# Cheaper skipped expert blocks in the second FFN pass (PE and ScalarE), and a deeper gather ring in the final combine

A Trainium2 kernel in raw Bass for eight cores, reviewed for correctness before it was run.

## The reference

~~~python
import numpy as np
import jax
import jax.numpy as jnp
def _softmax(x, axis=-1):
    return jax.nn.softmax(x, axis=axis)
def _gelu(x):
    return jax.nn.gelu(x, approximate=True)
def _silu(x):
    return jax.nn.silu(x)
def _sigmoid(x):
    return jax.nn.sigmoid(x)
def _layernorm(x, axis=-1, eps=1e-5):
    m = jnp.mean(x, axis=axis, keepdims=True)
    v = jnp.var(x, axis=axis, keepdims=True)
    return (x - m) / jnp.sqrt(v + eps)
def _scatter_add(tgt, idx, src, axis=0):
    return tgt.at[idx].add(src)
def _segment_sum(src, seg, n):
    return jax.ops.segment_sum(src, seg, n)
kernel_name = 'mk_macaron_d1_jaxref_1024_676659'
def setup_inputs(seed: int = 0):
    np.random.seed(seed)
    _w = jnp.asarray
    def _L0_attn_setup():
        import jax, jax.numpy as jnp
        import numpy as np
        D_MODEL = 1024
        N_HEADS = 16
        HEAD_DIM = D_MODEL // N_HEADS
        WINDOW = 64
        HALF = WINDOW // 2
        CHUNK = WINDOW
        B, S = (4, 4096)
        key = jax.random.key(seed)
        ks = jax.random.split(key, 6)
        s = 0.02
        D = D_MODEL
        return {'x': jax.random.normal(ks[0], (B, S, D), jnp.float32), 'Wq': jax.random.normal(ks[1], (D, D), jnp.float32) * s, 'bq': jnp.zeros((D,), jnp.float32), 'Wk': jax.random.normal(ks[2], (D, D), jnp.float32) * s, 'bk': jnp.zeros((D,), jnp.float32), 'Wv': jax.random.normal(ks[3], (D, D), jnp.float32) * s, 'bv': jnp.zeros((D,), jnp.float32), 'Wo': jax.random.normal(ks[4], (D, D), jnp.float32) * s, 'bo': jnp.zeros((D,), jnp.float32)}
    _L0_attn_in = _L0_attn_setup()
    def _L0_ffn_setup():
        import jax, jax.numpy as jnp
        import numpy as np
        B, L, D = (2, 2048, 1024)
        E = 15
        H = D * 1
        K = 3
        T = 1.0
        key = jax.random.key(seed)
        ks = jax.random.split(key, 12)
        s = 0.02
        return {'x': jax.random.normal(ks[0], (B, L, D), dtype=jnp.float32), 'router_W': jax.random.normal(ks[1], (D, E), dtype=jnp.float32) * s, 'router_b': jnp.zeros((E,), dtype=jnp.float32), 'sW1': jax.random.normal(ks[2], (D, H), dtype=jnp.float32) * s, 'sb1': jnp.zeros((H,), dtype=jnp.float32), 'sW2': jax.random.normal(ks[3], (H, D), dtype=jnp.float32) * s, 'sb2': jnp.zeros((D,), dtype=jnp.float32), 'eW1': jax.random.normal(ks[4], (E, D, H), dtype=jnp.float32) * s, 'eb1': jnp.zeros((E, H), dtype=jnp.float32), 'eW2': jax.random.normal(ks[5], (E, H, D), dtype=jnp.float32) * s, 'eb2': jnp.zeros((E, D), dtype=jnp.float32)}
    _L0_ffn_in = _L0_ffn_setup()
    _d = {
        "L0_attn_x": _L0_attn_in["x"],
        "L0_attn_Wq": _L0_attn_in["Wq"],
        "L0_attn_bq": _L0_attn_in["bq"],
        "L0_attn_Wk": _L0_attn_in["Wk"],
        "L0_attn_bk": _L0_attn_in["bk"],
        "L0_attn_Wv": _L0_attn_in["Wv"],
        "L0_attn_bv": _L0_attn_in["bv"],
        "L0_attn_Wo": _L0_attn_in["Wo"],
        "L0_attn_bo": _L0_attn_in["bo"],
        "L0_ffn_router_W": _L0_ffn_in["router_W"],
        "L0_ffn_router_b": _L0_ffn_in["router_b"],
        "L0_ffn_sW1": _L0_ffn_in["sW1"],
        "L0_ffn_sb1": _L0_ffn_in["sb1"],
        "L0_ffn_sW2": _L0_ffn_in["sW2"],
        "L0_ffn_sb2": _L0_ffn_in["sb2"],
        "L0_ffn_eW1": _L0_ffn_in["eW1"],
        "L0_ffn_eb1": _L0_ffn_in["eb1"],
        "L0_ffn_eW2": _L0_ffn_in["eW2"],
        "L0_ffn_eb2": _L0_ffn_in["eb2"],
    }
    _x0 = _d["L0_attn_x"]
    _d["L0_attn_x"] = jax.random.normal(jax.random.fold_in(jax.random.key(seed), 1), (1, 16384, 1024), dtype=_x0.dtype)
    del _x0
    return _d
def reference(L0_attn_x, L0_attn_Wq, L0_attn_bq, L0_attn_Wk, L0_attn_bk, L0_attn_Wv, L0_attn_bv, L0_attn_Wo, L0_attn_bo, L0_ffn_router_W, L0_ffn_router_b, L0_ffn_sW1, L0_ffn_sb1, L0_ffn_sW2, L0_ffn_sb2, L0_ffn_eW1, L0_ffn_eb1, L0_ffn_eW2, L0_ffn_eb2):
    def _L0_attn_ref(x, Wq, bq, Wk, bk, Wv, bv, Wo, bo):
        import jax, jax.numpy as jnp
        import numpy as np
        D_MODEL = 1024
        N_HEADS = 16
        HEAD_DIM = D_MODEL // N_HEADS
        WINDOW = 64
        HALF = WINDOW // 2
        CHUNK = WINDOW
        B, S = (4, 4096)
        b, s, d = x.shape
        h, hd = (N_HEADS, HEAD_DIM)
        scale = 1.0 / np.sqrt(hd).astype(np.float32)
        q = (x @ Wq.T + bq).reshape(b, s, h, hd)
        k = (x @ Wk.T + bk).reshape(b, s, h, hd)
        v = (x @ Wv.T + bv).reshape(b, s, h, hd)
        c = CHUNK
        nb = s // c
        qc = q.reshape(b, nb, c, h, hd)
        pad = jnp.zeros((b, c, h, hd), q.dtype)
        kp = jnp.concatenate([pad, k, pad], axis=1).reshape(b, nb + 2, c, h, hd)
        vp = jnp.concatenate([pad, v, pad], axis=1).reshape(b, nb + 2, c, h, hd)
        k3 = jnp.concatenate([kp[:, :-2], kp[:, 1:-1], kp[:, 2:]], axis=2)
        v3 = jnp.concatenate([vp[:, :-2], vp[:, 1:-1], vp[:, 2:]], axis=2)
        scores = jnp.einsum('bnqhd,bnkhd->bhnqk', qc, k3) * scale
        i = jnp.arange(c)[:, None]
        j = jnp.arange(3 * c)[None, :]
        rel = j - c - i
        band = (rel >= -HALF) & (rel <= HALF)
        n = jnp.arange(nb)[:, None, None]
        keypos = n * c + (j - c)[None, :, :]
        valid = band[None, :, :] & (keypos >= 0) & (keypos < s)
        attn = jax.nn.softmax(jnp.where(valid[None, None], scores, -jnp.inf), axis=-1)
        ctx = jnp.einsum('bhnqk,bnkhd->bnqhd', attn, v3).reshape(b, s, d)
        return ctx @ Wo.T + bo
    def _L0_ffn_ref(x, router_W, router_b, sW1, sb1, sW2, sb2, eW1, eb1, eW2, eb2):
        import jax, jax.numpy as jnp
        import numpy as np
        B, L, D = (2, 2048, 1024)
        E = 15
        H = D * 1
        K = 3
        T = 1.0
        b, l, d = x.shape
        n = b * l
        xt = x.reshape(n, d)
        shared = jax.nn.relu(xt @ sW1 + sb1) @ sW2 + sb2
        logits = xt @ router_W + router_b
        probs = jax.nn.softmax(logits / T, axis=-1)
        top_p, top_i = jax.lax.top_k(probs, K)
        cw = jnp.zeros((n, E), dtype=probs.dtype)
        cw = cw.at[jnp.arange(n)[:, None], top_i].set(top_p)
        h = jax.nn.relu(jnp.einsum('nd,edh->neh', xt, eW1) + eb1)
        ye = jnp.einsum('neh,ehd->ned', h, eW2) + eb2
        routed = jnp.einsum('ned,ne->nd', ye, cw)
        return (shared + routed).reshape(b, l, d)
    x = L0_attn_x
    x = x + 0.5 * _L0_ffn_ref(_layernorm(x, axis=-1), L0_ffn_router_W, L0_ffn_router_b, L0_ffn_sW1, L0_ffn_sb1, L0_ffn_sW2, L0_ffn_sb2, L0_ffn_eW1, L0_ffn_eb1, L0_ffn_eW2, L0_ffn_eb2)
    x = x + _L0_attn_ref(_layernorm(x, axis=-1), L0_attn_Wq, L0_attn_bq, L0_attn_Wk, L0_attn_bk, L0_attn_Wv, L0_attn_bv, L0_attn_Wo, L0_attn_bo)
    x = x + 0.5 * _L0_ffn_ref(_layernorm(x, axis=-1), L0_ffn_router_W, L0_ffn_router_b, L0_ffn_sW1, L0_ffn_sb1, L0_ffn_sW2, L0_ffn_sb2, L0_ffn_eW1, L0_ffn_eb1, L0_ffn_eW2, L0_ffn_eb2)
    return x
~~~

## The kernel before

This version passed the check below.

Parts that the change does not touch are left out, as marked.

~~~python
import numpy as np
from contextlib import ExitStack
import concourse.bass as bass
import concourse.mybir as mybir
from concourse.bass_utils import run_bass_kernel_spmd
F32 = mybir.dt.float32
BF16 = mybir.dt.bfloat16
I32 = mybir.dt.int32
U32 = mybir.dt.uint32
AF = mybir.ActivationFunctionType
ALU = mybir.AluOpType
AX = mybir.AxisListType
P = 128
D = 1024
DC = 8
TOWN = 2048
HALO = 32
TX = TOWN + 2 * HALO
NE = 15
NH = 16
HD = 64
TOPK = 3
EPS = 1e-5
NEG = -1.0e9
NCORE = 8
SEQ = 16384
FAR = 1048576.0
CAP1, CAP3 = 512, 640
NB1, NB3 = NE * CAP1 // P, NE * CAP3 // P
NBX = 80
NRA, NRB, RA_EXP = 5, 3, 1
CONV_1, CONV_A, CONV_3, DIRECT = (12, 13), (0, 1, 2, 3, 5, 6, 7, 8), (10, 11), (4, 9, 14)
C_ID, C_UP, C_IO, C_ON = 0, 128, 256, 384
F_IO, F_VAL, F_INV, F_PIX, F_EPS = 0, 15, 32, 49, 50
NCF = 52
class Sig:
    def __init__(self, es, nc, name, book):
        self.h = es.enter_context(nc.semaphore(name))
        self.n = 0
        self.book = book.setdefault(name, {})
    def up(self, key, by=1):
        self.n += by
        self.book[key] = self.n
        return self.h, by
    def again(self, by=1):
        return self.h, by
    def at(self, key):
        return self.h, self.book.get(key, 1)
class Mem:
    def __init__(self, nc, base):
        self.nc = nc
        self.off = base
        self.k = 0
    def at(self, off, shape, dt):
        self.k += 1
        return self.nc.alloc_sbuf_tensor_at(f"m{self.k}", shape, dt, offset=off).ap()
    def take(self, shape, dt):
        sz = 1
        for d in shape[1:]:
            sz *= d
        sz *= 2 if dt == BF16 else 4
        o = self.off
        self.off = (o + sz + 31) // 32 * 32
        return self.at(o, shape, dt)
def emit(nc, book):
    x = nc.dram_tensor("x", [TX, D], F32, kind="ExternalInput").ap()
    cbt = nc.dram_tensor("cbt", [P, 512], F32, kind="ExternalInput").ap()
    cft = nc.dram_tensor("cft", [P, NCF], F32, kind="ExternalInput").ap()
    masks = nc.dram_tensor("masks", [P, 3, 192], F32, kind="ExternalInput").ap()
    WqT = nc.dram_tensor("WqT", [D, D], F32, kind="ExternalInput").ap()
    WkT = nc.dram_tensor("WkT", [D, D], F32, kind="ExternalInput").ap()
    WvT = nc.dram_tensor("WvT", [D, D], F32, kind="ExternalInput").ap()
    WoT = nc.dram_tensor("WoT", [D, D], F32, kind="ExternalInput").ap()
    colb = nc.dram_tensor("colb", [P, 24], F32, kind="ExternalInput").ap()
    bv = nc.dram_tensor("bv", [1, D], F32, kind="ExternalInput").ap()
    bo = nc.dram_tensor("bo", [1, D], F32, kind="ExternalInput").ap()
    rW = nc.dram_tensor("rW", [D, NE], F32, kind="ExternalInput").ap()
    rbias = nc.dram_tensor("rbias", [NE], F32, kind="ExternalInput").ap()
    sW1 = nc.dram_tensor("sW1", [D, D], F32, kind="ExternalInput").ap()
    sW2 = nc.dram_tensor("sW2", [D, D], F32, kind="ExternalInput").ap()
    sb2 = nc.dram_tensor("sb2", [1, D], F32, kind="ExternalInput").ap()
    eW1 = nc.dram_tensor("eW1", [NE, D, D], F32, kind="ExternalInput").ap()
    eW2 = nc.dram_tensor("eW2", [NE, D, D], F32, kind="ExternalInput").ap()
    eb1 = nc.dram_tensor("eb1", [P, DC * NE], F32, kind="ExternalInput").ap()
    eb2 = nc.dram_tensor("eb2", [NE, D], F32, kind="ExternalInput").ap()
    out = nc.dram_tensor("out", [TOWN, D], F32, kind="ExternalOutput").ap()
    zd1 = nc.dram_tensor("zd1", [TX + 1, D], BF16).ap()
    zd3 = nc.dram_tensor("zd3", [TOWN + 1, D], BF16).ap()
    wb = nc.dram_tensor("wb", [NE + 1, 2, P, DC * D], BF16).ap()
    Yd1 = nc.dram_tensor("Yd1", [NB1 * P, D], F32).ap()
    Yd3 = nc.dram_tensor("Yd3", [NB3 * P, D], F32).ap()
    es = ExitStack()
    with es:
# ... lines 94 to 97 left out
        R = mem.take([P, 17, D], F32)
        RG = mem.off
# ... lines 100 to 105 left out
        XT = mem.take([P, DC, 512], BF16)
        H0 = mem.off
        H = mem.take([P, DC, 512], BF16)
# ... lines 109 to 175 left out
        bank = [es.enter_context(nc.psum_tensor(f"bk{i}", [P, 512], F32)).ap() for i in range(8)]
# ... lines 177 to 197 left out
        posd = sig("pos_done")
        posr = sig("pos_read")
        abr = sig("slot_onehots_ready")
        abd = sig("slot_onehots_used")
        idr = sig("idx_ready")
        cwr = sig("cw_ready")
        m1d = sig("mm1_done")
        hr = sig("h_ready")
        m2d = sig("mm2_done")
        yev = sig("mm2_out")
        gx = [sig(f"rows_gathered{i}") for i in range(5)]
        yst = [sig(f"y_stored{i}") for i in range(2)]
        gy = [sig(f"y_gathered{i}") for i in range(6)]
        cmb = sig("combined")
        outs = sig("out_stored")
        fbw = sig("general_w_loaded")
        fbm1 = sig("general_mm1")
        fbh = sig("general_h")
        fbm2 = sig("general_mm2")
        fbr = sig("general_r")
        scd = sig("scores_done")
        mxr = sig("max_ready")
        exr = sig("exp_ready")
        rcr = sig("recip_ready")
        nrm = sig("normalized")
# ... lines 223 to 232 left out
        def new_unit(tag):
            units[tag] = len(units)
        def wslot(tag):
            return ring[:, units[tag] % 4]
        def from_wb(tag):
            return tag[0] in ("p3", "t") and tag[1] not in DIRECT
        def pe_need_w(pe, tag):
            u = units[tag]
            if from_wb(tag):
# ... lines 242 to 244 left out
        def convert(g, e, m, c0, cn):
            W = (eW1, eW2)[m]
# ... lines 247 to 275 left out
        def ffn(ps, nch, early, cap, zd, Yd, nblk, subs, load_x, first_w, converted, next_w, split):
# ... lines 277 to 390 left out
            for i in range(nsub):
                for b in range(subs[i][2]):
                    ybn[(i, b)] = len(ybn)
            nf = nch * NE
            IO = iota15.unsqueeze(1).broadcast_to((P, nch, NE))
# ... lines 396 to 400 left out
            def flat(t):
                return t[:, 0:nch, :].rearrange("p a b -> p (a b)")
            def skipped(pe):
                return pe.matmul(bank[7][0:16, 0:16], ident[:, 0:16], ident[:, 0:16], start=True, stop=True)
            def mm1(pe, i, nb, again=False):
                w = P * nb
                for b in range(subs[i][2]):
                    pe.wait_ge(*tev.at((ps, tseq[("gt", i, b)])))
                pe_need_w(pe, (ps, subs[i][0], 1))
                wt = wslot((ps, subs[i][0], 1))
                for dh in range(8):
                    n = hseq[("m1", i, dh)]
                    if n >= 2:
                        pe.wait_ge(*hr.at((ps, n - 2)))
                    for c in range(DC):
                        mm = pe.matmul(bank[2 + n % 2][:, 0:w], wt[:, c, dh * P:(dh + 1) * P],
                                       XT[:, c, 0:w] if subs[i][2] == 4 else XT5[:, c, :],
                                       start=(c == 0), stop=(c == DC - 1))
                    mm.then_inc(*(m1d.again() if again else m1d.up((ps, i, dh))))
            def mm2(pe, i, blocks, again=False):
                wt = wslot((ps, subs[i][0], 2))
                for b in blocks:
                    for n in range(2):
                        q = yseq[("m2", i, b, n)]
                        if q >= 3:
                            pe.wait_ge(*yev.at((ps, q - 3)))
                        for c in range(DC):
                            mm = pe.matmul(ybank[q % 3], H[:, c, b * P:b * P + P],
                                           wt[:, c, 512 * n:512 * n + 512],
                                           start=(c == 0), stop=(c == DC - 1))
                        mm.then_inc(*(m2d.again() if again else m2d.up((ps, i, b, n))))
            def pe_prog(pe):
                cnt = pe.alloc_register(f"rows_of_expert_{ps}")
                for it in seq:
                    k = it[0]
# ... lines 436 to 455 left out
                    elif k == "pos":
                        pe.wait_ge(*pfx.at(ps))
                        pe.matmul(bank[7][:, 256:256 + nf], upper, flat(Mk), start=True, stop=False)
                        pe.matmul(bank[7][:, 256:256 + nf], ones, flat(X1), start=False, stop=True)
                        pe.matmul(cntb, ones, tot, start=True, stop=True).then_inc(*posd.up(ps))
                    elif k == "ivp":
                        j = it[1]
# ... lines 463 to 470 left out
                    elif k == "s1":
                        _, g, dh = it
                        n = hseq[it]
                        c0, w = gcols(g)
                        if dh == 0:
                            for j in groups[g]:
                                pe.wait_ge(*tev.at((ps, tseq[("t", j)])))
                            pe_need_w(pe, sh + (1,))
                        if n >= 2:
                            pe.wait_ge(*hr.at((ps, n - 2)))
                        wt = wslot(sh + (1,))
                        for c in range(DC):
                            mm = pe.matmul(bank[2 + n % 2][:, 0:w], wt[:, c, dh * P:(dh + 1) * P],
                                           zT[:, c, c0:c0 + w], start=(c == 0), stop=(c == DC - 1))
                        mm.then_inc(*m1d.up((ps, "s", g, dh)))
                    elif k == "m1":
                        i = it[1]
                        r, _, nb = subs[i]
                        if not split:
                            mm1(pe, i, nb)
                        elif nb == 4:
                            if i == 0:
                                pe.wait_ge(*idr.at(ps))
                            pe.reg_load(cnt, nint[0:1, r:r + 1])
                            with pe.If_lt(cnt, 3 * P + 1):
                                mm1(pe, i, 3)
                            with pe.Else():
                                mm1(pe, i, 4, True)
                        else:
                            pe.wait_ge(*tev.at((ps, tseq[("gt", i, 0)])))
                            with pe.If_lt(cnt, 4 * P + 1):
                                for dh in range(8):
                                    skipped(pe).then_inc(*m1d.up((ps, i, dh)))
                            with pe.Else():
                                mm1(pe, i, 1, True)
                    elif k == "s2":
                        _, g, b, n = it
                        q = yseq[it]
                        w = cn[groups[g][b]]
                        if b == 0 and n == 0:
                            pe.wait_ge(*hr.at((ps, hseq[("s1", g, 7)])))
                            pe_need_w(pe, sh + (2,))
                        if q >= 3:
                            pe.wait_ge(*yev.at((ps, q - 3)))
                        wt = wslot(sh + (2,))
                        for c in range(DC):
                            mm = pe.matmul(ybank[q % 3][0:w, :], H[:, c, b * P:b * P + w],
                                           wt[:, c, 512 * n:512 * n + 512], start=(c == 0), stop=(c == DC - 1))
                        mm.then_inc(*m2d.up((ps, "s", g, b, n)))
                    elif k == "m2":
                        _, i, b = it
                        if b == 0:
                            pe.wait_ge(*hr.at((ps, hseq[("m1", i, 7)])))
                            pe_need_w(pe, (ps, subs[i][0], 2))
                        if not split or (subs[i][2] == 4 and b < 3):
                            mm2(pe, i, [b])
                        else:
                            with pe.If_lt(cnt, (3 * P if subs[i][2] == 4 else 4 * P) + 1):
                                for n in range(2):
                                    skipped(pe).then_inc(*m2d.up((ps, i, b, n)))
                            with pe.Else():
                                mm2(pe, i, [b], True)
                    elif k == "gt":
                        _, i, b = it
                        n = tseq[it]
                        h = home(i, b)
                        pe.wait_ge(*gx[h].at((ps, i)))
                        if n >= 2:
                            pe.wait_ge(*tev.at((ps, n - 2)))
                        pt = bankh[n % 2].rearrange("p (c t) -> p c t", t=P)
                        for c in range(DC):
                            mm = pe.transpose(pt[:, c, :], xg[h][:, c * P:(c + 1) * P], ident)
# ... lines 543 to 548 left out
                            pe.wait_ge(*tev.at((ps, n - 2)))
                        pe.transpose(bankh[n % 2][0:16, 0:P], cwb[:, j, :], ident).then_inc(*tdn.up((ps, n)))
                    elif k == "bi":
                        j = it[1]
                        pe.wait_ge(*tev.at((ps, tseq[it])))
                        for h2 in range(2):
                            q = yseq[("bi", j, h2)]
                            if q >= 3:
                                pe.wait_ge(*yev.at((ps, q - 3)))
                            pe.matmul(ybank[q % 3][0:cn[j], :], cwT[:, j % 2, 0:cn[j]],
                                      biasT[0:16, 512 * h2:512 * h2 + 512],
                                      start=True, stop=True).then_inc(*m2d.up((ps, "bi", j, h2)))
            def act_prog(s):
                if load_x:
                    for g in range(4):
                        s.dma_start(R[:, 4 * g:4 * g + 4, :],
                                    x[512 * g:512 * g + 512, :].rearrange("(j p) d -> p j d", p=P)
                                    ).then_inc(*xs[g].up("x", 16))
                    s.dma_start(R[0:2 * HALO, 16, :], x[TOWN:TX, :]).then_inc(*xs[4].up("x", 16))
                for it in seq:
                    k = it[0]
                    if k == "st":
                        g = it[1]
                        if g == 0 and load_x:
                            s.wait_ge(*ldh.at("end"))
                        a, b = groups[g][0], groups[g][-1] + 1
                        s.wait_ge(*mvr.at((ps, g)))
                        w = cn[a]
                        s.activation(rstd[0:w, a:b], mv[0:w, a:b, 1], AF.Sqrt,
                                     bias=epsc[0:w, :]).then_inc(*sdr.up((ps, g)))
                    elif k == "z":
                        j = it[1]
# ... lines 581 to 584 left out
                        w = cn[j]
                        s.activation(xb[j % 4][0:w, :], R[0:w, j, :], AF.Identity, bias=nmr[0:w, j:j + 1],
                                     scale=rstd[0:w, j:j + 1]).then_inc(*zr.up((ps, j)))
                    elif k == "t":
# ... lines 589 to 594 left out
                        s.wait_ge(*lga.at(ps))
                        s.activation(flat(ex), flat(ex), AF.Exp)
                        s.activation(e3[:, :, 0:nch], e3[:, :, 0:nch], AF.Exp).then_inc(*lge.up(ps))
                    elif k == "s1":
                        _, g, dh = it
                        n = hseq[it]
                        w = gcols(g)[1]
                        s.wait_ge(*m1d.at((ps, "s", g, dh)))
                        s.activation(H[:, dh, 0:w], bank[2 + n % 2][:, 0:w], AF.Relu,
                                     bias=sb1c[:, dh:dh + 1]).then_inc(*hr.up((ps, n)))
                    elif k == "m1":
                        i = it[1]
                        w = P * subs[i][2]
                        for dh in range(8):
                            n = hseq[("m1", i, dh)]
                            s.wait_ge(*m1d.at((ps, i, dh)))
                            s.activation(H[:, dh, 0:w], bank[2 + n % 2][:, 0:w], AF.Relu,
                                         bias=eb1c[:, dh, subs[i][0]:subs[i][0] + 1]).then_inc(*hr.up((ps, n)))
                    elif k == "gt":
                        _, i, b = it
                        n = tseq[it]
                        s.wait_ge(*tdn.at((ps, n)))
                        if i == 0:
                            s.wait_ge(*idr.at(ps))
                        pt = bankh[n % 2].rearrange("p (c t) -> p c t", t=P)
                        s.copy(xt(i, b), pt).then_inc(*tev.up((ps, n)))
                    elif k == "bt":
                        j = it[1]
                        n = tseq[("bi", j)]
                        s.wait_ge(*tdn.at((ps, n)))
                        if j >= 2:
                            s.wait_ge(*m2d.at((ps, "bi", j - 2, 1)))
                        s.copy(cwT[:, j % 2, :], bankh[n % 2][0:16, 0:P]).then_inc(*tev.up((ps, n)))
            def dve_prog(v):
                def bce(t):
                    return t.unsqueeze(2).broadcast_to((P, nch, NE))
                if load_x:
                    zr0 = Ys[0][0:1, 0:512]
# ... lines 633 to 646 left out
                    v.drain()
                    v.nop().then_inc(*cs.up("split"))
                for it in seq:
                    k = it[0]
                    if k == "st":
# ... lines 652 to 662 left out
                        v.drain()
                        v.nop().then_inc(*mvr.up((ps, g)))
                        a, b = groups[g][0], groups[g][-1] + 1
                        v.wait_ge(*sdr.at((ps, g)))
# ... lines 667 to 671 left out
                        v.drain()
                        v.nop().then_inc(*nrr.up((ps, g)))
                    elif k == "ra" and it[1] == 0:
                        if load_x:
# ... lines 676 to 689 left out
                    elif k == "ra" and it[1] == 1:
# ... lines 691 to 697 left out
                        v.drain()
                        v.nop().then_inc(*lga.up(ps))
                    elif k == "ra" and it[1] == 2:
                        for q in range(TOPK):
# ... lines 702 to 713 left out
                    elif k == "ra" and it[1] == 3:
# ... lines 715 to 731 left out
                        v.drain()
                        v.nop().then_inc(*pfx.up(ps))
                    elif k == "ra" and it[1] == 4:
                        v.wait_ge(*lge.at(ps))
# ... lines 736 to 745 left out
                    elif k == "rb" and it[1] == 0:
# ... lines 747 to 762 left out
                        v.drain()
                        v.nop().then_inc(*posr.up(ps))
                        v.tensor_tensor(out=q2, in0=q2, in1=ov, op=ALU.add)
                        v.drain()
# ... lines 767 to 773 left out
                    elif k == "rb" and it[1] == 2:
                        inv = cf[:, F_INV:F_INV + nch].unsqueeze(1).broadcast_to((P, TOPK, nch))
                        SF, SI = Sf[:, :, 0:nch], Si[:, :, 0:nch]
# ... lines 777 to 789 left out
                    elif k == "ivd":
# ... lines 791 to 793 left out
                        A, B = Ab[j % 2], Bb[j % 2]
# ... lines 795 to 805 left out
                        v.drain()
                        v.nop().then_inc(*abr.up((ps, j)))
                    elif k == "idx":
                        v.wait_ge(*abd.at((ps, nch - 1)))
# ... lines 810 to 814 left out
                        v.drain()
                        v.nop().then_inc(*idr.up(ps))
                    elif k == "cw":
                        for q in range(TOPK):
# ... lines 819 to 829 left out
                        v.drain()
                        v.nop().then_inc(*cwr.up(ps))
                    elif k == "s2":
                        _, g, b, n = it
                        j = groups[g][b]
                        w = cn[j]
                        q = yseq[it]
                        v.wait_ge(*m2d.at((ps, "s", g, b, n)))
                        dst = R[0:w, j, 512 * n:512 * n + 512]
                        v.scalar_tensor_tensor(out=dst, in0=ybank[q % 3][0:w, :], scalar=0.5, in1=dst,
                                               op0=ALU.mult, op1=ALU.add).then_inc(*yev.up((ps, q)))
                    elif k == "m2":
# ... lines 842 to 845 left out
                        for n in range(2):
                            q = yseq[it + (n,)]
                            v.wait_ge(*m2d.at((ps, i, b, n)))
                            v.tensor_copy(Ys[yb % 2][:, 512 * n:512 * n + 512],
                                          ybank[q % 3]).then_inc(*yev.up((ps, q)))
                    elif k == "bi":
                        j = it[1]
                        w = cn[j]
                        for n in range(2):
                            q = yseq[("bi", j, n)]
                            v.wait_ge(*m2d.at((ps, "bi", j, n)))
                            dst = R[0:w, j, 512 * n:512 * n + 512]
                            v.tensor_tensor(out=dst, in0=ybank[q % 3][0:w, :], in1=dst,
                                            op=ALU.add).then_inc(*yev.up((ps, q)))
            def sp_prog(sy):
                if load_x:
# ... lines 862 to 865 left out
                    sy.dma_start(rbb, rbias.partition_broadcast(P)).then_inc(*ldh.up("rbb", 16))
                    sy.dma_start(eb1c, eb1.rearrange("p (c e) -> p c e", e=NE)).then_inc(*ldh.up("end", 16))
                    sy.wait_ge(*cs.at("split"))
                    hz = Ys[0][0:1, 0:512].bitcast(BF16)
                    sy.dma_start(zd1[0:1, :], hz).then_inc(*ld2.up("z1", 16))
# ... lines 871 to 898 left out
            def pool_prog(g):
                def gather(i):
# ... lines 901 to 906 left out
                    for b in range(nb):
# ... lines 908 to 911 left out
                        g.indirect_dma_start(xg[h], None, zd, bass.IndirectOffsetOnAxis(
                            ap=idx[:, b0 + b:b0 + b + 1], axis=0)).then_inc(*gx[h].up((ps, i), 16))
                if load_x:
                    g.dma_start(cb, cbt).then_inc(*ld.up("cb", 16))
# ... lines 916 to 951 left out
            with nc.If(fv > 0):
                with nc.Block(no_gpsimd_drain=True) as blk:
# ... lines 954 to 991 left out
                    def _(s):
                        n = 0
                        for e in range(NE):
                            for gi in range(ng):
                                w = gcols(gi)[1]
                                for dh in range(8):
                                    s.wait_ge(*fbm1.at((ps, n)))
                                    s.activation(H[:, dh, 0:w], bank[2 + n % 2][:, 0:w], AF.Relu,
                                                 bias=eb1c[:, dh, e:e + 1]).then_inc(*fbh.up((ps, n)))
                                    n += 1
                    @blk.vector
# ... lines 1003 to 1015 left out
        def attention(first_w, next_wb):
# ... lines 1017 to 1019 left out
            KT = [am.take([P, DC, 256], BF16) for _ in range(3)]
            V = [am.take([P, D], BF16) for _ in range(6)]
# ... lines 1022 to 1024 left out
            QT = [am.take([P, DC, 256], BF16) for _ in range(2)]
            CT = [am.take([P, DC, 256], BF16) for _ in range(2)]
            assert am.off == YS0
            esc = [am.take([P, 4, 192], BF16) for _ in range(2)]
            PT = [am.take([P, 2, 4, P], BF16) for _ in range(2)]
            assert am.off <= YS0 + 8192
            am.off = H0
            YC, YD = am.take([P, D], F32), am.take([P, D], F32)
            NU = 64
# ... lines 1034 to 1174 left out
            def pe_prog(pe):
                for it in seq:
# ... lines 1177 to 1198 left out
                    elif k == "V":
# ... lines 1200 to 1209 left out
                        pe.matmul(bk[0:w, :], ones[64:67, 0:w], biasT[64:67, 512 * n:512 * n + 512],
                                  start=False, stop=True).then_inc(*fld.up(it))
                    elif k == "O":
                        _, b, n = it
# ... lines 1214 to 1221 left out
                        pe.matmul(bk, ones[32:35, :], biasT[32:35, 512 * n:512 * n + 512],
                                  start=False, stop=True).then_inc(*fld.up(it))
                    elif k == "sc":
                        u = it[1]
# ... lines 1226 to 1279 left out
            def act_prog(s):
                for it in seq:
                    k = it[0]
                    if k == "s2a":
# ... lines 1284 to 1287 left out
                        s.activation(rstd[0:w, a:b], mv[0:w, a:b, 1], AF.Sqrt,
                                     bias=epsc[0:w, :]).then_inc(*sdr.up(("a", js)))
                    elif k == "z2":
                        j = it[1]
# ... lines 1292 to 1324 left out
                    elif k == "K":
# ... lines 1326 to 1330 left out
                        s.activation(KT[g % 3][:, do, 0:w], bank[6 + fseq[it] % 2][:, 0:w], AF.Identity,
                                     bias=bkc[:, do:do + 1]).then_inc(*fla.up(it))
                    elif k == "Q":
                        _, g, do = it
# ... lines 1335 to 1337 left out
                        s.activation(QT[g % 2][:, do, :], bank[6 + fseq[it] % 2][:, 0:256], AF.Identity,
                                     bias=bqc[:, do:do + 1], scale=0.125).then_inc(*fla.up(it))
                    elif k == "sc":
                        u = it[1]
# ... lines 1342 to 1344 left out
                        else:
                            s.wait_ge(*cmb.at(("a", (3, 2))))
                        for e in range(4):
                            ins = s.activation(esc[u % 2][:, e, :], sbk(u)[e // 2][:, 192 * (e % 2):192 * (e % 2) + 192],
# ... lines 1349 to 1368 left out
            def dve_prog(v):
                for it in seq:
                    k = it[0]
                    if k == "ca":
                        j, q = it[1]
                        w = P if j < 16 else 64
                        bf = buf[(j, q)]
                        v.wait_ge(*gy[bf].at(("a", (j, q))))
                        v.scalar_tensor_tensor(out=R[0:w, j, :], in0=Yg[bf][0:w, :], scalar=w3[0:w, q, j:j + 1],
                                               in1=R[0:w, j, :], op0=ALU.mult, op1=ALU.add)
                        v.drain()
                        v.nop().then_inc(*cmb.up(("a", (j, q))))
                    elif k == "s2a":
                        js = it[1]
# ... lines 1383 to 1390 left out
                        v.drain()
                        v.nop().then_inc(*mvr.up(("a", js)))
                    elif k == "s2b":
                        js = it[1]
# ... lines 1395 to 1436 left out
            def pool_prog(g):
                for it in seq:
# ... lines 1439 to 1443 left out
                    elif k == "cg":
# ... lines 1445 to 1447 left out
                        p0 = prev_in[(j, q)]
                        if p0 is not None:
                            g.wait_ge(*cmb.at(("a", p0)))
                        if bf == 5 and p0 is None:
                            g.wait_ge(*zr.at(("a", 16)))
                        g.indirect_dma_start(Yg[bf][0:w, :], None, Yd1, bass.IndirectOffsetOnAxis(
                            ap=Sc[0:w, q, j:j + 1], axis=0)).then_inc(*gy[bf].up(("a", (j, q)), 16))
                    elif k == "nm":
                        u = it[1]
# ... lines 1457 to 1460 left out
            def sp_prog(sy):
                for tag in next_wb:
                    load_wb(sy, tag)
            with nc.Block(no_gpsimd_drain=True) as blk:
                blk.tensor(pe_prog)
                blk.scalar(act_prog)
                blk.vector(dve_prog)
                blk.gpsimd(pool_prog)
                blk.sync(sp_prog)
        def tail(groups, late):
            fm = Mem(nc, XB0)
            fm.k = 3000
            Yg = [fm.take([P, D], F32) for _ in range(4)]
            sh = ("t", "s")
            seq = []
            cj = list(range(16))
            for g in late:
                seq.append(("sm1", g))
                seq += [("c", cj.pop(0)) for _ in range(3)]
                seq.append(("sm2", g))
                seq += [("c", cj.pop(0)) for _ in range(1)]
            seq += [("c", j) for j in cj]
            lateset = [j for g in late for j in groups[g]]
            done = []
            fin = []
            for it in seq:
                if it[0] == "c":
                    done.append(it[1])
            gq = [(j, q) for j in done for q in range(TOPK)]
            hs, ys = {}, {}
            for it in seq:
                if it[0] == "sm1":
                    for dh in range(8):
                        hs[(it[1], dh)] = len(hs)
                elif it[0] == "sm2":
                    for b in range(4):
                        for n in range(2):
                            ys[(it[1], b, n)] = len(ys)
            def pe_prog(pe):
                for it in seq:
                    if it[0] == "sm1":
                        g = it[1]
                        for dh in range(8):
# ... lines 1504 to 1506 left out
                            if n >= 2:
                                pe.wait_ge(*hr.at(("t", n - 2)))
                            wt = wslot(sh + (1,))
                            for c in range(DC):
                                mm = pe.matmul(bank[2 + n % 2], wt[:, c, dh * P:(dh + 1) * P],
                                               zT[:, c, 512 * g:512 * g + 512], start=(c == 0), stop=(c == DC - 1))
                            mm.then_inc(*m1d.up(("t", n)))
                    elif it[0] == "sm2":
                        g = it[1]
                        pe.wait_ge(*hr.at(("t", hs[(g, 7)])))
                        for b in range(4):
                            for n in range(2):
                                q = ys[(g, b, n)]
                                if b == 0:
                                    pe_need_w(pe, sh + (2,))
                                if q >= 3:
                                    pe.wait_ge(*yev.at(("t", q - 3)))
                                wt = wslot(sh + (2,))
                                for c in range(DC):
                                    mm = pe.matmul(bank[4 + q % 3], H[:, c, b * P:b * P + P],
                                                   wt[:, c, 512 * n:512 * n + 512],
                                                   start=(c == 0), stop=(c == DC - 1))
                                mm.then_inc(*m2d.up(("t", q)))
            def act_prog(s):
                for it in seq:
                    if it[0] == "sm1":
                        g = it[1]
                        for dh in range(8):
                            n = hs[(g, dh)]
                            s.wait_ge(*m1d.at(("t", n)))
                            s.activation(H[:, dh, :], bank[2 + n % 2], AF.Relu,
                                         bias=sb1c[:, dh:dh + 1]).then_inc(*hr.up(("t", n)))
            def dve_prog(v):
                for it in seq:
                    if it[0] == "c":
                        j = it[1]
                        for q in range(TOPK):
                            n = gq.index((j, q))
                            v.wait_ge(*gy[n % 4].at(("t", n)))
                            v.scalar_tensor_tensor(out=R[:, j, :], in0=Yg[n % 4], scalar=w3[:, q, j:j + 1],
                                                   in1=R[:, j, :], op0=ALU.mult, op1=ALU.add)
                            v.drain()
                            v.nop().then_inc(*cmb.up(("t", n)))
                    elif it[0] == "sm2":
                        g = it[1]
                        for b in range(4):
                            for n in range(2):
                                q = ys[(g, b, n)]
                                j = 4 * g + b
                                dst = R[:, j, 512 * n:512 * n + 512]
                                v.wait_ge(*m2d.at(("t", q)))
                                v.scalar_tensor_tensor(out=dst, in0=bank[4 + q % 3], scalar=0.5, in1=dst,
                                                       op0=ALU.mult, op1=ALU.add)
                                v.drain()
                                v.nop().then_inc(*yev.up(("t", q)))
            def pool_prog(g):
                for n in range(4):
                    j, q = gq[n]
                    g.indirect_dma_start(Yg[n % 4], None, Yd3, bass.IndirectOffsetOnAxis(
                        ap=Sc[:, q, j:j + 1], axis=0)).then_inc(*gy[n % 4].up(("t", n), 16))
                for n in range(4, len(gq)):
                    j, q = gq[n]
                    g.wait_ge(*cmb.at(("t", n - 4)))
                    g.indirect_dma_start(Yg[n % 4], None, Yd3, bass.IndirectOffsetOnAxis(
                        ap=Sc[:, q, j:j + 1], axis=0)).then_inc(*gy[n % 4].up(("t", n), 16))
            def sp_prog(sy):
                for j in done:
                    sy.wait_ge(*cmb.at(("t", gq.index((j, TOPK - 1)))))
                    if j in lateset:
                        sy.wait_ge(*yev.at(("t", ys[(j // 4, j % 4, 1)])))
                    sy.dma_start(out[P * j:P * (j + 1), :], R[:, j, :]).then_inc(*outs.up("end", 16))
                sy.wait_ge(*outs.at("end"))
            with nc.Block(no_gpsimd_drain=True) as blk:
                blk.tensor(pe_prog)
                blk.scalar(act_prog)
                blk.vector(dve_prog)
                blk.gpsimd(pool_prog)
# ... lines 1584 to 1600 left out
        first1 = [(("p1", "s", 1), sW1), (("p1", "s", 2), sW2), (("p1", 0, 1), eW1[0]), (("p1", 0, 2), eW2[0])]
        ffn("p1", 17, [0, 1, 2, 3, 4], CAP1, zd1, Yd1, NB1, subs1, True,
            first1, CONV_1, [("Wk", WkT), ("Wv", WvT)], False)
        attention([("Wq", WqT), ("Wo", WoT)], [("p3", "s", 1), ("p3", "s", 2), ("p3", 0, 1)])
# ... lines 1605 to 1689 left out
~~~

## The change

When an expert in the last FFN pass has few rows, its fifth block is skipped. The change makes that skip cheaper: one dummy matmul raises the semaphore for all skipped steps, and ScalarE reads the row count itself and replaces eight ReLU passes with one `nop` that signals all eight. The weight and hidden-layer waits move inside `mm2`, so a skipped block does not wait for them. The tail gathers expert rows into twelve buffers instead of four, using the two ring slots whose weights are no longer needed.

~~~diff
--- before.py
+++ after.py
@@ -41,8 +41,12 @@
     def up(self, key, by=1):
         self.n += by
         self.book[key] = self.n
         return self.h, by
+    def up_all(self, keys):
+        for k in keys:
+            self.up(k)
+        return self.h, len(keys)
     def again(self, by=1):
         return self.h, by
     def at(self, key):
         return self.h, self.book.get(key, 1)
@@ -206,9 +210,9 @@
         m2d = sig("mm2_done")
         yev = sig("mm2_out")
         gx = [sig(f"rows_gathered{i}") for i in range(5)]
         yst = [sig(f"y_stored{i}") for i in range(2)]
-        gy = [sig(f"y_gathered{i}") for i in range(6)]
+        gy = [sig(f"y_gathered{i}") for i in range(12)]
         cmb = sig("combined")
         outs = sig("out_stored")
         fbw = sig("general_w_loaded")
         fbm1 = sig("general_mm1")
@@ -418,8 +422,11 @@
                                        start=(c == 0), stop=(c == DC - 1))
                     mm.then_inc(*(m1d.again() if again else m1d.up((ps, i, dh))))
             def mm2(pe, i, blocks, again=False):
                 wt = wslot((ps, subs[i][0], 2))
+                if 0 in blocks:
+                    pe.wait_ge(*hr.at((ps, hseq[("m1", i, 7)])))
+                    pe_need_w(pe, (ps, subs[i][0], 2))
                 for b in blocks:
                     for n in range(2):
                         q = yseq[("m2", i, b, n)]
                         if q >= 3:
@@ -498,10 +505,9 @@
                                 mm1(pe, i, 4, True)
                         else:
                             pe.wait_ge(*tev.at((ps, tseq[("gt", i, 0)])))
                             with pe.If_lt(cnt, 4 * P + 1):
-                                for dh in range(8):
-                                    skipped(pe).then_inc(*m1d.up((ps, i, dh)))
+                                skipped(pe).then_inc(*m1d.up_all([(ps, i, dh) for dh in range(8)]))
                             with pe.Else():
                                 mm1(pe, i, 1, True)
                     elif k == "s2":
                         _, g, b, n = it
@@ -518,17 +524,13 @@
                                            wt[:, c, 512 * n:512 * n + 512], start=(c == 0), stop=(c == DC - 1))
                         mm.then_inc(*m2d.up((ps, "s", g, b, n)))
                     elif k == "m2":
                         _, i, b = it
-                        if b == 0:
-                            pe.wait_ge(*hr.at((ps, hseq[("m1", i, 7)])))
-                            pe_need_w(pe, (ps, subs[i][0], 2))
                         if not split or (subs[i][2] == 4 and b < 3):
                             mm2(pe, i, [b])
                         else:
                             with pe.If_lt(cnt, (3 * P if subs[i][2] == 4 else 4 * P) + 1):
-                                for n in range(2):
-                                    skipped(pe).then_inc(*m2d.up((ps, i, b, n)))
+                                skipped(pe).then_inc(*m2d.up_all([(ps, i, b, n) for n in range(2)]))
                             with pe.Else():
                                 mm2(pe, i, [b], True)
                     elif k == "gt":
                         _, i, b = it
@@ -557,9 +559,18 @@
                                 pe.wait_ge(*yev.at((ps, q - 3)))
                             pe.matmul(ybank[q % 3][0:cn[j], :], cwT[:, j % 2, 0:cn[j]],
                                       biasT[0:16, 512 * h2:512 * h2 + 512],
                                       start=True, stop=True).then_inc(*m2d.up((ps, "bi", j, h2)))
+            def relu1(s, i, again=False):
+                w = P * subs[i][2]
+                for dh in range(8):
+                    n = hseq[("m1", i, dh)]
+                    s.wait_ge(*m1d.at((ps, i, dh)))
+                    s.activation(H[:, dh, 0:w], bank[2 + n % 2][:, 0:w], AF.Relu,
+                                 bias=eb1c[:, dh, subs[i][0]:subs[i][0] + 1]
+                                 ).then_inc(*(hr.again() if again else hr.up((ps, n))))
             def act_prog(s):
+                cnt = s.alloc_register(f"rows_of_expert_act_{ps}")
                 if load_x:
                     for g in range(4):
                         s.dma_start(R[:, 4 * g:4 * g + 4, :],
                                     x[512 * g:512 * g + 512, :].rearrange("(j p) d -> p j d", p=P)
@@ -603,14 +614,18 @@
                         s.activation(H[:, dh, 0:w], bank[2 + n % 2][:, 0:w], AF.Relu,
                                      bias=sb1c[:, dh:dh + 1]).then_inc(*hr.up((ps, n)))
                     elif k == "m1":
                         i = it[1]
-                        w = P * subs[i][2]
-                        for dh in range(8):
-                            n = hseq[("m1", i, dh)]
-                            s.wait_ge(*m1d.at((ps, i, dh)))
-                            s.activation(H[:, dh, 0:w], bank[2 + n % 2][:, 0:w], AF.Relu,
-                                         bias=eb1c[:, dh, subs[i][0]:subs[i][0] + 1]).then_inc(*hr.up((ps, n)))
+                        if split and subs[i][2] == 4:
+                            s.reg_load(cnt, nint[0:1, subs[i][0]:subs[i][0] + 1])
+                        if subs[i][2] == 4:
+                            relu1(s, i)
+                        else:
+                            s.wait_ge(*m1d.at((ps, i, 7)))
+                            with s.If_lt(cnt, 4 * P + 1):
+                                s.nop().then_inc(*hr.up_all([(ps, hseq[("m1", i, dh)]) for dh in range(8)]))
+                            with s.Else():
+                                relu1(s, i, True)
                     elif k == "gt":
                         _, i, b = it
                         n = tseq[it]
                         s.wait_ge(*tdn.at((ps, n)))
@@ -1470,8 +1485,12 @@
         def tail(groups, late):
             fm = Mem(nc, XB0)
             fm.k = 3000
             Yg = [fm.take([P, D], F32) for _ in range(4)]
+            fm.off = RG + 2 * 16384
+            Yg += [fm.take([P, D], F32) for _ in range(8)]
+            assert fm.off <= ZT0
+            NG = len(Yg)
             sh = ("t", "s")
             seq = []
             cj = list(range(16))
             for g in late:
@@ -1541,10 +1560,10 @@
                     if it[0] == "c":
                         j = it[1]
                         for q in range(TOPK):
                             n = gq.index((j, q))
-                            v.wait_ge(*gy[n % 4].at(("t", n)))
-                            v.scalar_tensor_tensor(out=R[:, j, :], in0=Yg[n % 4], scalar=w3[:, q, j:j + 1],
+                            v.wait_ge(*gy[n % NG].at(("t", n)))
+                            v.scalar_tensor_tensor(out=R[:, j, :], in0=Yg[n % NG], scalar=w3[:, q, j:j + 1],
                                                    in1=R[:, j, :], op0=ALU.mult, op1=ALU.add)
                             v.drain()
                             v.nop().then_inc(*cmb.up(("t", n)))
                     elif it[0] == "sm2":
@@ -1559,17 +1578,17 @@
                                                        op0=ALU.mult, op1=ALU.add)
                                 v.drain()
                                 v.nop().then_inc(*yev.up(("t", q)))
             def pool_prog(g):
-                for n in range(4):
+                for n in range(NG):
                     j, q = gq[n]
-                    g.indirect_dma_start(Yg[n % 4], None, Yd3, bass.IndirectOffsetOnAxis(
-                        ap=Sc[:, q, j:j + 1], axis=0)).then_inc(*gy[n % 4].up(("t", n), 16))
-                for n in range(4, len(gq)):
+                    g.indirect_dma_start(Yg[n % NG], None, Yd3, bass.IndirectOffsetOnAxis(
+                        ap=Sc[:, q, j:j + 1], axis=0)).then_inc(*gy[n % NG].up(("t", n), 16))
+                for n in range(NG, len(gq)):
                     j, q = gq[n]
-                    g.wait_ge(*cmb.at(("t", n - 4)))
-                    g.indirect_dma_start(Yg[n % 4], None, Yd3, bass.IndirectOffsetOnAxis(
-                        ap=Sc[:, q, j:j + 1], axis=0)).then_inc(*gy[n % 4].up(("t", n), 16))
+                    g.wait_ge(*cmb.at(("t", n - NG)))
+                    g.indirect_dma_start(Yg[n % NG], None, Yd3, bass.IndirectOffsetOnAxis(
+                        ap=Sc[:, q, j:j + 1], axis=0)).then_inc(*gy[n % NG].up(("t", n), 16))
             def sp_prog(sy):
                 for j in done:
                     sy.wait_ge(*cmb.at(("t", gq.index((j, TOPK - 1)))))
                     if j in lateset:
~~~

## The check

The check is the build for the chip, then a run in the instruction-level simulator with its race detector on. The run must end, and the outputs must be finite and agree with the reference within bounds. The ways it can end:

A. it passes
B. a data race: two accesses to the same memory (SBUF, PSUM or DRAM) that nothing orders, a PSUM bank conflict among them
C. a semaphore race: a wait that different increments can meet, or an increment or clear that is not ordered with a wait and can change what the wait sees
D. deadlock or hang: instructions wait on each other for ever, whether the build finds the cycle, the simulator stops, or the run times out
E. NaN or inf turns up in an output or on the way
F. wrong values: finite, but they differ from the reference by more than the check allows
G. a read of memory that was never written or still holds another tile's data, or an access out of bounds
H. the build refuses the kernel: no space, an operand or instruction that the hardware rules do not allow, or a check of the builder such as low-precision accumulation
I. the chip stops the program with an error

## The review, before the run

**Fifth-block sub, expert over 512 rows (least trust).** ScalarE's new code for a one-block sub is `s.wait_ge(*m1d.at((ps, i, 7)))`, then `s.If_lt(cnt, 4 * P + 1)`, then `relu1(s, i, True)` in the `Else`. The wait stands before the branch, so it holds on both paths.

- Skip path: PE issues one `skipped(pe)` with `up_all` over eight keys. `m1d` rises by 8, the wait is met, and the `nop` raises `hr` by 8. This is sound.
- Taken path: PE runs `mm1(pe, i, 1, True)`. Let `m1d` stand at M and `hr` at R. dh=0 and dh=1 wait only on the previous sub's `hr`, so `m1d` reaches M+2.
- At dh=2, `pe.wait_ge(*hr.at((ps, n - 2)))` names this sub's own dh=0 and needs R+1. Only ScalarE's first ReLU of this sub raises `hr` to R+1.
- ScalarE is still waiting for M+8. Neither engine can move. The old loop waited on `m1d` one dh at a time, which suits two PSUM banks, `bank[2 + n % 2]`.

**Is that path taken?** It needs `cnt` of at least 513 in p3. The mean is 2048·3/15 ≈ 410 rows.

- The first FFN adds a token-independent shift, because ReLU has a positive mean: 0.5·0.255·0.64 ≈ 0.08 per feature. Attention raises it to roughly 0.09.
- Through the router this shifts each expert's logit by about 0.09 of its spread, or about 50 rows per expert. Sampling adds about 18 rows per core.
- The largest of 15 experts over 8 cores comes to about 530.
- `CAP1, CAP3 = 512, 640` agrees: the later pass was given a fifth block although it has fewer tokens.

**Semaphore books.** `up_all` books consecutive values. The `Else` branches use `again()`, so both paths add 8 to `m1d`, 8 to `hr` and 2 to `m2d`. Totals match.

**The `nop` on `hr`.** The Trainium skill's PSUM page warns that a `nop` increment is not a completion signal. Here the previous sub's ReLUs have already completed: `mm2` waits for their last `hr` before its first block, and the skipped matmul comes later in PE order. That matmul's `m1d` is what ScalarE waits for.

**`cnt` on ScalarE.** `reg_load` of `nint` has no `idr` wait of its own. ScalarE's `gt` step for i == 0 waits `idr` before the first m1, so the read is ordered. PE and ScalarE load the same entry.

**Moved waits.** The four-block sub still runs block 0 unconditionally through `mm2`, with `0 in blocks`. A skipped fifth block reads neither H nor weights, so it needs neither wait.

**Skipped `m2d` by two.** VectorE still copies the old `ybank` contents. The next real matmul into each bank waits `yev` of q − 3. Safe.

**Tail buffers.** Counting ring units: p1 32, Wk/Wv/Wq/Wo 4, p3 32, so the tail's weights are units 68 and 69, slots 0 and 1. Eight 4096-byte buffers from `RG + 2 * 16384` fill slots 2 and 3, if the ring starts at `RG`. Those slots' last readers finished in an earlier Block, on whose end the old `XB0` buffers also relied. The assert against `ZT0` bounds the space.

**Tail semaphores.** Each `gy[n % NG]` has one gather in flight. Reuse waits `cmb` of n − 12, raised after a drain. The higher `gy` values left by attention are carried in the book.

**Build.** A compute increment of 8 or 2 is unusual, since the skill's overview speaks of increments by 1. A refusal is possible but less likely. Numerics are unchanged: on skip, H is never read.

Chances: A 0.13, B 0.03, C 0.04, D 0.72, E 0.01, F 0.01, G 0.01, H 0.04, I 0.01.

Forecast: D

## The result

The version deadlocked.

~~~text
DeadlockException: Deadlock detected!
simulate(): machine quiescent with 5 timeline(s) still parked — deadlock:
  core 0 I-29501: parked on SemWait { wait: SyncWait { sync_type: semaphore, id: 155, ant_name: Some("h_ready"), wait_mode: sem_ge_imm, wait_value: Some(313), wait_reg: None }, receive_overhead_ns: 12 }
  core 0 I-32539: parked on SemWait { wait: SyncWait { sync_type: semaphore, id: 154, ant_name: Some("mm1_done"), wait_mode: sem_ge_imm, wait_value: Some(320), wait_reg: None }, receive_overhead_ns: 4 }
  core 0 I-33545: parked on SemWait { wait: SyncWait { sync_type: semaphore, id: 156, ant_name: Some("mm2_done"), wait_mode: sem_ge_imm, wait_value: Some(313), wait_reg: None }, receive_overhead_ns: 11 }
  core 0 I-33891: parked on SemWait { wait: SyncWait { sync_type: semaphore, id: 154, ant_name: Some("mm1_done"), wait_mode: sem_ge_imm, wait_value: Some(320), wait_reg: None }, receive_overhead_ns: 0 }
  core 0 I-34164: parked on SemWait { wait: SyncWait { sync_type: semaphore, id: 142, ant_name: Some("transposed"), wait_mode: sem_ge_imm, wait_value: Some(171), wait_reg: None }, receive_overhead_ns: 8 }
  Core 0: PE waits for ACT, ACT waits for PE.
  The program has branches, so an instruction said to be still to come may never run.
  Core 0: PE is stuck at I-29501 (EventSemaphore, just before kernel.py:420): h_ready (Sem155) is 312 and must be >= 313. ACT I-32542 (NoOp, just before kernel.py:568) would add 8, but comes 2 instructions after I-32539, where ACT is stuck; 126 more instructions would add to it.
  Core 0: ACT is stuck at I-32539 (EventSemaphore, just after kernel.py:635): mm1_done (Sem154) is 314 and must be >= 320. PE I-29509 (Matmult, kernel.py:420) would add 1, but comes 8 instructions after I-29501, where PE is stuck; 171 more instructions would add to it.
  Core 0: SP is stuck at I-33891 (EventSemaphore, just before kernel.py:265): mm1_done (Sem154) is 314 and must be >= 320. PE I-29509 (Matmult, kernel.py:420) would add 1, but comes 8 instructions after I-29501, where PE is stuck; 171 more instructions would add to it.
  Core 0: PL is stuck at I-34164 (EventSemaphore, just before kernel.py:927): transposed (Sem142) is 169 and must be >= 171. PE I-29583 (Matmult, kernel.py:552) would add 1, but comes 81 instructions after I-29501, where PE is stuck; 31 more instructions would add to it.
[cut]
~~~

## The repair

A later version passed the same check. Against the failing version:

~~~diff
--- before.py
+++ after.py
@@ -614,20 +614,20 @@
                         s.activation(H[:, dh, 0:w], bank[2 + n % 2][:, 0:w], AF.Relu,
                                      bias=sb1c[:, dh:dh + 1]).then_inc(*hr.up((ps, n)))
                     elif k == "m1":
                         i = it[1]
                         if split and subs[i][2] == 4:
                             s.reg_load(cnt, nint[0:1, subs[i][0]:subs[i][0] + 1])
                         if subs[i][2] == 4:
                             relu1(s, i)
                         else:
-                            s.wait_ge(*m1d.at((ps, i, 7)))
                             with s.If_lt(cnt, 4 * P + 1):
+                                s.wait_ge(*m1d.at((ps, i, 7)))
                                 s.nop().then_inc(*hr.up_all([(ps, hseq[("m1", i, dh)]) for dh in range(8)]))
                             with s.Else():
                                 relu1(s, i, True)
                     elif k == "gt":
                         _, i, b = it
                         n = tseq[it]
                         s.wait_ge(*tdn.at((ps, n)))
                         if i == 0:
                             s.wait_ge(*idr.at(ps))
~~~

## Why

**The lines.** In ScalarE's `m1` step, the branch for a one-block sub begins with `s.wait_ge(*m1d.at((ps, i, 7)))`. This stands before `with s.If_lt(cnt, 4 * P + 1):`, so it also holds for the `Else` branch, `relu1(s, i, True)`. On PE, the matching `Else` runs `mm1(pe, i, 1, True)`. Its loop waits `pe.wait_ge(*hr.at((ps, n - 2)))` before each `dh`, because the results share two PSUM banks, `bank[2 + n % 2]`.

**Which branch ran.** PE's skip branch raises `mm1_done` by 8 with one matmul. The message shows 314 against a wanted 320, so the sub began at 320 − 8 = 312 and two single increments have arrived. PE is therefore inside `mm1`: this expert has more than 512 rows. The tool also finds PE's next increment 8 instructions past its wait, which is the loop of `DC = 8` matmuls.

**PE in code order**, with `h_ready` at 312:
1. dh=0 and dh=1 wait on `h_ready` values that earlier steps supplied. They run, and `mm1_done` goes to 313 and 314.
2. dh=2 waits for this sub's own dh=0 ReLU, `h_ready` ≥ 313.
3. The increments that take `mm1_done` from 314 to 320 (dh=2 to 7) come after that wait.

**ScalarE in code order:**
1. It waits for `mm1_done` ≥ 320.
2. Then comes the branch.
3. The first ReLU, which would take `h_ready` to 313, comes after both. So does the `nop` on the other path, which the tool names as adding 8.

PE waits at 312 for 313, which only ScalarE can supply. ScalarE waits at 314 for 320, which only PE can supply. This is the cycle "PE waits for ACT, ACT waits for PE".

The tool traces the waits of SP (`mm1_done` 320) and Pool (`transposed` 171) to PE instructions behind the stuck wait. The explanation for the fifth wait, on `mm2_done`, is not in the printed part. In the code shown, that semaphore is raised only by PE.

The version before had no such wait. ScalarE waited on `mm1_done` one `dh` at a time, in step with PE's two banks, on both paths.

**The repair.** The wait moves inside the `If_lt` body, ahead of the `nop`. On the `Else` path, `relu1` waits for 313 first, runs the dh=0 ReLU and raises `h_ready` to 313, so PE's dh=2 can go. On the skip path the wait for 320 is harmless: one PE matmul raises all 8, and before it PE waits for no `h_ready` increment of this sub. This cures the cycle; it does not merely silence the report.

The repair changes nothing else. `up_all`, the skipped matmul that raises a semaphore by 8 or 2, the waits moved into `mm2`, the register load on ScalarE and the twelve-buffer tail all remain in the version that passed. They have nothing to do with the deadlock.

**Not settled.** The evidence does not give the number of rows. The printed lines cover only core 0. Whether the wait before the `nop` could be dropped altogether is not run.

## On a chip

The chip would hang too, whenever some expert has more than 512 rows on a core in the last pass, because two engines each wait on a semaphore that only the other can raise. This rests on the code and on the Trainium skill's page "Debugging Trainium Hangs", which lists an unsatisfiable set of semaphore waits among the causes of a kernel hang. With every expert at 512 rows or fewer the skip path runs and this cycle does not arise, by the code; not run.

## The review in hindsight

The forecast of D was right, for the right cause. The deciding step was noting that the wait "stands before the branch, so it holds on both paths", and then counting the taken path: `m1d` reaches M+2, dh=2 needs R+1, and ScalarE still wants M+8. The run shows those figures with M and R both 312: 314, 313 and 320.

The other necessary step was asking whether any expert exceeds 512 rows. The estimate of about 530 was a rough argument, supported by `CAP3 = 640`. The run confirms that the path was taken but gives no row count. No real flaw stands out in the part that decided the answer.

## What to carry to other kernels

When a per-step handshake between two engines is replaced by one bulk wait, check every branch that the wait covers. A wait for the last of eight steps placed before an `If`/`Else` is safe only if, on every branch, the producer can reach that step without anything that the waiter does after that wait. With two PSUM banks used in turn under a wait for step n − 2, as here, the producer gets two steps ahead and no further. Count the path that rare data takes with real semaphore values: here the common skip path was sound and the full path hung.
